# A change to a kernel

A Trainium2 kernel in raw Bass. Each change is traced through the code before it is run; then its result is given, and at the end why.

## The inputs

From the reference program:

~~~python
kernel_name = 'mk_prb_d1_jaxref_r4_d9dd17'
~~~

The reference program's inputs, by name, type and shape:

~~~text
L0_attn_x: float32 [8, 1024, 256]
L0_attn_Wq: float32 [256, 256]
L0_attn_Wk: float32 [128, 256]
L0_attn_Wv: float32 [128, 256]
L0_attn_Wo: float32 [256, 256]
L0_attn_bo: float32 [256]
L0_ffn_weight_q: int8 [256, 256]
L0_ffn_weight_scale: float32 [256]
L0_ffn_bias: float32 [256]
~~~

## The kernel

This version passes the check below. Parts that the changes do not touch are left out, as marked.

~~~python
from contextlib import ExitStack
import numpy as np
import concourse.bass as bass
import concourse.mybir as mybir
from concourse.alu_op_type import AluOpType as ALU
F32 = mybir.dt.float32
BF16 = mybir.dt.bfloat16
I8 = mybir.dt.int8
I32 = mybir.dt.int32
ACT = mybir.ActivationFunctionType
AX_X = mybir.AxisListType.X
P = 128
BATCH, SEQ, EMBED = 8, 1024, 256
HEADS, KV_HEADS, HEAD_DIM = 16, 8, 16
GROUP = HEADS // KV_HEADS
TOKENS = BATCH * SEQ
TILES = TOKENS // P
UNITS = BATCH * KV_HEADS
BLOCKS = SEQ // P
HALF = SEQ // 2
EC = EMBED // P
PARTS = 3
QK_CHUNKS = 3
STRIP = 32
STRIPS = P // STRIP
PAIRS = ((3, 0, 0, 0, 1), (2, 1, 0, 0, 1), (1, 2, 0, 0, 0))
SPLIT_ROWS = sum(p[0] for p in PAIRS) * HEAD_DIM
ALIBI_ROWS = 3 * BLOCKS
ROW_K = SPLIT_ROWS + ALIBI_ROWS
MAX_ROWS = 2
COL_K = ROW_K + MAX_ROWS
V_COLS = 32
MAXIMA = MAX_ROWS * GROUP * BLOCKS
LN_EPS = 1e-5
Q_EPS = 1e-6
Q_MAX = 127.0
ROUND = 12582912.0
SCALE = HEAD_DIM ** -0.5
PREP_AHEAD = 11
X_AHEAD = PREP_AHEAD + 3
NORMED = 3
SCALES = 4
OUT_BEHIND = 9
BANKS = 3
RING = 32
TURN = 32
QUARTER = SEQ // 4
PBUFS = 4
SETS = 4
SLOTS = 2 * BLOCKS
def flags_of(u):
    return dict(
        turns=u + PREP_AHEAD < TILES,
        made=0 < u and u - 1 + PREP_AHEAD < TILES,
        normed=u + 1 + PREP_AHEAD < TILES,
        stats=u + 2 + PREP_AHEAD < TILES,
        prev=u > 0,
        proj=u >= OUT_BEHIND,
        next_x=u + X_AHEAD < TILES,
        next_att=u + 1 >= OUT_BEHIND,
        row_heads=max(0, min(GROUP, UNITS - 1 - u)),
        row_set=u + 3 < UNITS,
        last=u == UNITS - 1,
    )
def ring_places():
    places = {}
    for u in range(UNITS):
        f = flags_of(u)
        for c in range(BLOCKS):
            items = [(u, c, e, h) for e in range(GROUP) for h in range(2)]
            if c == 1:
                items += [(u, "outputs")] * (f["made"] or f["proj"])
                items += [(u, "turns")] * f["turns"] + [(u, "qkv")] * f["made"]
            if c == 5 and not f["last"]:
                items.insert(3, (u, "maxima"))
            for item in items:
                places[item] = len(places)
    return places
PLACE = ring_places()
SET_LOADS = (1 + GROUP) * len(PAIRS) + 1
WHOLE_SET = SET_LOADS + 1
def alibi_rows():
    tok = np.arange(SEQ)
    block, inside = tok // P, tok % P
    onehot = (block[None, :] == np.arange(BLOCKS)[:, None]).astype(np.float64)
    far = np.arange(BLOCKS)[:, None] - block[None, :]
    q = np.stack([2.0 ** -(1 + e) * np.concatenate([onehot, onehot, onehot * inside])
                  for e in range(GROUP)], 1)
    one = np.concatenate([-float(P) * abs(far), np.sign(far) * inside[None, :], -np.sign(far) * 1.0])
    k = np.stack([np.concatenate([4.0 ** -g * one, np.ones((MAX_ROWS, SEQ))])
                  for g in range(KV_HEADS)])
    dist = -abs(np.arange(P)[:, None] - np.arange(P)[None, :]).astype(np.float64)
    d = np.stack([np.concatenate([2.0 ** -(GROUP * g + e + 1) * dist for e in range(GROUP)], 1)
                  for g in range(KV_HEADS)])
    return [a.astype(np.dtype("bfloat16")) for a in (q, k, d)]
def build(nc, x, wqk_t, wv_t, wo_t, w8_t, w_scale, bias_attn, bias_lin, q_alibi, k_alibi, diag,
          eye, parts_dram, att_dram, out):
    ctx = ExitStack()
    with ctx:
        def sb(name, shape, dt=F32):
            return ctx.enter_context(nc.sbuf_tensor(name, shape, dt))
        def sem(name):
            return ctx.enter_context(nc.semaphore(name))
# ... lines 104 to 111 left out
        eye_f = sb("eye_f", [P, P])
        eye_b = sb("eye_b", [P, P], BF16)
        half_pow = sb("half_pow", [P, 1])
        base = sb("base", [P, RING, EMBED])
        stats = sb("stats", [P, 2, 6])
        mean_var = sb("mean_var", [P, 2, 2])
        rstd = sb("rstd", [P, 2, 2])
        xn = sb("xn", [P, NORMED, EMBED])
        amax = sb("amax", [P, 2, 1])
        xscale = sb("xscale", [P, SCALES, 1])
        xinv = sb("xinv", [P, SCALES, 1])
        xround = sb("xround", [P, EMBED])
        xq = sb("xq", [P, 2, EMBED], BF16)
        xn_t = sb("xn_t", [P, 2, EC, P])
        xq_t = sb("xq_t", [P, 2, EC, P], BF16)
# ... lines 127 to 130 left out
        proj = sb("proj", [P, 2, EMBED])
# ... lines 132 to 148 left out
        ps_row = [ctx.enter_context(nc.psum_tensor(f"ps_row{i}", [P, SEQ], F32)) for i in range(2)]
        ps_ring = [ctx.enter_context(nc.psum_tensor(f"ps_ring{i}", [P, HALF], F32))
                   for i in range(BANKS)]
        ps_pv = ctx.enter_context(nc.psum_tensor("ps_pv", [P, HALF], F32))
        early = [(ps_row[i][:, 0:HALF], ps_row[i][:, HALF:SEQ]) for i in range(2)]
        def ring_bank(*item):
            return ps_ring[PLACE[item] % BANKS][:, :]
        def max_turn(bank):
            return bank.bitcast(BF16)[0:MAXIMA, 0:P]
        def xq_turn(bank):
            return bank.bitcast(BF16)[:, 2 * EMBED:3 * EMBED]
        def turned_blocks():
            return pv_turned[:, :].rearrange("p (i k c) -> p i k c", i=2, c=TURN)
        def last_bank(t):
            banks = [ps_row[i][:, h * HALF:(h + 1) * HALF] for i in range(2) for h in range(2)]
            banks += [ps_ring[0], ps_ring[1], ps_pv, ps_ring[2]]
            return banks[t % BLOCKS][:, 0:EMBED]
# ... lines 166 to 170 left out
        w8_ready = sem("w8_ready")
        first_x_loaded = [sem(f"first_x_loaded{i}") for i in range(2)]
        x_loaded = sem("x_loaded")
        stats_ready = sem("stats_ready")
        rstd_ready = sem("rstd_ready")
        xn_ready = sem("xn_ready")
        xscale_ready = sem("xscale_ready")
        xq_ready = sem("xq_ready")
        xn_turned = sem("xn_turned")
        xn_t_ready = sem("xn_t_ready")
        qkv_made = sem("qkv_made")
# ... lines 182 to 187 left out
        xq_turned = sem("xq_turned")
        xq_t_ready = sem("xq_t_ready")
        lin_made = sem("lin_made")
# ... lines 191 to 199 left out
        ring_filled = sem("ring_filled")
        ring_freed = sem("ring_freed")
# ... lines 202 to 217 left out
        CONSTS = 16 * 5
        ALIBI = 16
        def wait(eng, s, value):
            if value > 0:
                eng.wait_ge(s, value)
        def wait_filled(eng, *item):
            eng.wait_ge(ring_filled, PLACE[item] + 1)
        def wait_freed(eng, *item):
            eng.wait_ge(ring_freed, PLACE[item] + 1)
        def wait_xq_turned(eng, t):
            if t >= PREP_AHEAD:
                wait_filled(eng, t - PREP_AHEAD, "turns")
            else:
                wait(eng, xq_turned, t + 1)
        def wait_lin_kept(eng, t):
            u = t - PREP_AHEAD + 1
            if t < PREP_AHEAD:
                wait(eng, lin_scaled, t + 1)
            elif flags_of(u)["proj"]:
                eng.wait_ge(lin_scaled, PREP_AHEAD + u - OUT_BEHIND + 1)
            else:
                wait_freed(eng, u, "outputs")
        def run_units(unit):
            for u in range(UNITS):
                unit(u, flags_of(u))
        def set_count(u, slot, loads):
            return 16 * (WHOLE_SET * ((u - slot) // SETS) + loads)
        def staggered(step):
            for k in range(PREP_AHEAD + 1):
                step(k if k < PREP_AHEAD else None, k - 1 if k else None, k % 2)
        block = ctx.enter_context(nc.Block())
        @block.sync
        def _(sp):
            def load_x(t):
                sp.dma_start(base[:, t % RING, :],
                             x[bass.ds(t * P, P), :]).then_inc(x_loaded, 16)
            def store_parts(t, par):
                wait(sp, low_ready, t + 1)
                sp.dma_start(parts_dram.rearrange("p m (c t) -> p (m c) t", c=QK_CHUNKS)[
                    :, :, bass.ds(t * P, P)],
                    parts[:, par, :, :].rearrange("p m (c n) -> p (m c) n", n=P)).then_inc(
                        parts_stored[par], 16)
            def wait_parts(tiles, par):
                wait(sp, parts_stored[0], 16 * ((tiles + par) // 2))
                wait(sp, parts_stored[1], 16 * ((tiles - par) // 2))
            def load_set(u, slot):
                g, tok = u % KV_HEADS, (u // KV_HEADS) * SEQ
                def rows(dst, chunk, row, pick):
                    at = 0
                    for n, q_part, q_step, k_part, k_step in PAIRS:
                        part, step = (q_part, q_step) if pick == "q" else (k_part, k_step)
                        src = parts_dram[bass.ds(row, HEAD_DIM), part:part + (n if step else 1),
                                         bass.ds(chunk * TOKENS + tok, SEQ)]
                        if not step:
                            src = src.broadcast_to([HEAD_DIM, n, SEQ])
                        sp.dma_start(dst[at:at + n * HEAD_DIM, :], src).then_inc(
                            set_loaded[slot], 16)
                        at += n * HEAD_DIM
                pairs = KV_HEADS // (QK_CHUNKS - 1)
                rows(k_set[:, slot, :], QK_CHUNKS - 1, g * HEAD_DIM, "k")
                for e in range(GROUP):
                    rows(q_set[:, slot, e, :], g // pairs, (g % pairs * GROUP + e) * HEAD_DIM, "q")
                sp.dma_start(k_set[SPLIT_ROWS:COL_K, slot, :],
                             k_alibi[bass.ds(g, 1), :, :].rearrange("a r s -> (a r) s")).then_inc(
                                 set_loaded[slot], 16)
            def place_max(u, slot):
                if u == 0:
                    sp.wait_ge(max_t_ready, 1)
                else:
                    wait_freed(sp, u - 1, "maxima")
                sp.dma_start(q_set[ROW_K:COL_K, slot, :, :].rearrange(
                    "m e (a r) -> m (e a) r", r=P),
                    neg_max_t[:, :]).then_inc(set_loaded[slot], 16)
            def store_att(u):
                wait(sp, att_unit_ready, u + 1)
                for e in range(GROUP):
                    dst = att_dram[bass.ds((u % KV_HEADS * GROUP + e) * HEAD_DIM, HEAD_DIM),
                                   bass.ds(u // KV_HEADS * SEQ, SEQ)]
                    sp.dma_start(dst.rearrange("d (j n) -> j d n", n=QUARTER),
                                 att_unit[e * P // GROUP:(e + 1) * P // GROUP, :]).then_inc(
                                     att_stored, 16)
            def load_att_t(t, par):
                wait(sp, att_stored, 16 * GROUP * (t // BLOCKS + 1) * BLOCKS)
                if t >= 2:
                    wait_filled(sp, t - 2 + OUT_BEHIND, "outputs")
                sp.dma_start(att_t[:, par, :, :], att_dram[:, bass.ds(t * P, P)].rearrange(
                    "(c p) n -> p c n", p=P)).then_inc(att_t_loaded[par], 16)
# ... lines 305 to 315 left out
            for dst, src in ((wscale, w_scale), (bias, bias_attn), (bias2, bias_lin)):
                sp.dma_start(dst[:, :], src.unsqueeze(0).broadcast_to([P, EMBED])).then_inc(
                    consts_loaded, 16)
            sp.dma_start(q_set[SPLIT_ROWS:ROW_K, :, :, :].rearrange("r s e n -> r s (e n)"),
                         q_alibi.rearrange("r e n -> r (e n)").unsqueeze(1).broadcast_to(
                             [ALIBI_ROWS, SETS, GROUP * SEQ])).then_inc(alibi_loaded, 16)
            sp.dma_start(near_bias[:, :, :], diag.rearrange("g p n -> p g n")).then_inc(
                near_loaded, 16)
            def next_x(t):
                wait(sp, x_loaded, 16 * (t - X_AHEAD))
                load_x(t)
            for t in range(BLOCKS):
                store_parts(t, t % 2)
            wait_parts(BLOCKS, 0)
            for u in range(3):
                load_set(u, u)
                store_parts(BLOCKS + u, (BLOCKS + u) % 2)
            place_max(0, 0)
            def unit(u, f):
                if f["next_x"]:
                    next_x(u + X_AHEAD)
                if f["prev"]:
                    store_att(u - 1)
                if f["made"]:
                    store_parts(u - 1 + PREP_AHEAD, (u - 1 + PREP_AHEAD) % 2)
                if not f["last"]:
                    place_max(u + 1, (u + 1) % SETS)
                if f["row_set"]:
                    tiles = min(u + PREP_AHEAD, TILES)
                    wait_parts(tiles, tiles % 2)
                    if u > 0:
                        wait_filled(sp, u - 1, BLOCKS - 1, GROUP - 1, 1)
                    load_set(u + 3, (u + 3) % SETS)
                if f["next_att"]:
                    load_att_t(u + 1 - OUT_BEHIND, (u + 1 - OUT_BEHIND) % 2)
                if f["proj"]:
                    store_out(u - OUT_BEHIND, (u - OUT_BEHIND) % 2)
            def store_out(t, par):
                wait(sp, out_ready, t + 1)
                sp.dma_start(out[bass.ds(t * P, P), :], out_tile[:, par, :]).then_inc(
                    out_stored[par], 16)
# ... lines 357 to 371 left out
        def _(pool):
            pool.memset(half_pow[:, :], -0.5).then_inc(consts_made, 1)
            pool.memset(v_unit[:, :, :, HEAD_DIM + 1:V_COLS], 0.0).then_inc(consts_made, 1)
            pool.memset(v_unit[:, :, :, HEAD_DIM:HEAD_DIM + 1], 1.0).then_inc(consts_made, 1)
            pool.wait_ge(consts_made, 3)
            def find_rstd(t, par):
                wait(pool, stats_ready, 2 * (t + 1))
                wait(pool, xn_ready, t - 1)
                pool.tensor_scalar(rstd[:, par, 0:1], mean_var[:, par, 1:2], LN_EPS, 1.0, ALU.add,
                                   ALU.mult).then_inc(rstd_ready, 1)
                wait(pool, rstd_ready, 2 * t + 1)
                pool.tensor_tensor(rstd[:, par, 1:2], rstd[:, par, 0:1], half_pow[:, :],
                                   ALU.pow).then_inc(rstd_ready, 1)
            def find_low(t, par):
                wait(pool, middle_ready, t + 1)
                pool.tensor_tensor(parts[:, par, 2, :], rest[:, par, :], parts[:, par, 1, :],
                                   ALU.subtract).then_inc(low_ready, 1)
            def add_linear(t, par):
                here = base[:, t % RING, :]
                wait_lin_kept(pool, t)
                pool.tensor_tensor(here, here, bias[:, :], ALU.add).then_inc(base_ready, 1)
                wait(pool, base_ready, 2 * t + 1)
                pool.tensor_tensor(here, here, lin[:, par, :], ALU.add).then_inc(base_ready, 1)
            def gather_v(u, par):
                wait(pool, pv_done, BLOCKS * (u - 1))
                src = v_all[:, bass.ds((u // KV_HEADS) % (RING // BLOCKS) * BLOCKS, BLOCKS),
                            bass.ds(u % KV_HEADS * HEAD_DIM, HEAD_DIM)]
                pool.tensor_copy(v_unit[:, par, :, 0:HEAD_DIM], src).then_inc(v_unit_ready, 1)
# ... lines 400 to 413 left out
                find_rstd(t, t % 2)
            gather_v(0, 0)
            pool.wait_ge(near_ready, 1)
            def weigh_near(u, c):
                wait_freed(pool, u, c, GROUP - 1, 1)
                here = probs[:, c % PBUFS, :, c * P:(c + 1) * P]
                pool.tensor_tensor(here, here, near[:, u % KV_HEADS, :].rearrange(
                    "p (e n) -> p e n", e=GROUP), ALU.mult).then_inc(weighted, 1)
            def split_max(u):
                pool.wait_ge(row_max_found, BLOCKS * GROUP * (u + 1))
                if u >= 2:
                    wait_filled(pool, u - 2, "maxima")
                maxima = row_max[:, u % 2, :, :].rearrange("p e a -> p (e a)")
                pool.tensor_copy(neg_max[:, 0, :], maxima).then_inc(max_split, 1)
                pool.wait_ge(max_split, 2 * u + 1)
                pool.tensor_tensor(neg_max[:, 1, :], maxima, neg_max[:, 0, :],
                                   ALU.subtract).then_inc(max_split, 1)
            def round_scaled(t):
                pool.wait_ge(xscale_ready, 3 * (t + 1))
                pool.wait_ge(xq_ready, 2 * t)
                pool.tensor_scalar(xround[:, :], xn[:, t % NORMED, :], xinv[:, t % SCALES, :],
                                   ROUND, ALU.mult, ALU.add).then_inc(xq_ready, 1)
            def keep_rounded(t):
                pool.wait_ge(xq_ready, 2 * t + 1)
                wait_xq_turned(pool, t - 2)
                pool.tensor_scalar(xq[:, t % 2, :], xround[:, :], -ROUND, Q_MAX, ALU.add,
                                   ALU.min).then_inc(xq_ready, 1)
            def split_high(t):
                wait_freed(pool, t - PREP_AHEAD + 1, "qkv")
                wait(pool, parts_stored[t % 2], 16 * (t // 2))
                pool.tensor_copy(parts[:, t % 2, 0, :], qk[:, t % 2, :]).then_inc(high_ready, 1)
                pool.wait_ge(high_ready, t + 1)
                pool.tensor_tensor(rest[:, t % 2, :], qk[:, t % 2, :], parts[:, t % 2, 0, :],
                                   ALU.subtract).then_inc(rest_ready, 1)
            def split_middle(t):
                pool.wait_ge(rest_ready, t + 1)
                pool.tensor_copy(parts[:, t % 2, 1, :], rest[:, t % 2, :]).then_inc(
                    middle_ready, 1)
                find_low(t, t % 2)
            def weigh_linear(t):
                wait_lin_kept(pool, t)
                pool.tensor_tensor(lin[:, t % 2, :], lin[:, t % 2, :], wscale[:, :],
                                   ALU.mult).then_inc(lin_weighted, 1)
                pool.wait_ge(lin_weighted, t - PREP_AHEAD + 1)
                add_linear(t, t % 2)
            def finish(t):
                wait_freed(pool, t + OUT_BEHIND, "outputs")
                pool.wait_ge(base_ready, 2 * (t + 1))
                wait(pool, out_stored[t % 2], 16 * (t // 2))
                pool.tensor_tensor(out_tile[:, t % 2, :], proj[:, t % 2, :], base[:, t % RING, :],
                                   ALU.add).then_inc(out_ready, 1)
            def unit(u, f):
                t = u + PREP_AHEAD
                for c in range(BLOCKS):
                    weigh_near(u, c)
                    if c == 1 and f["made"]:
                        split_high(t - 1)
                    if c == 2 and f["made"]:
                        split_middle(t - 1)
                    if c == 3 and f["normed"]:
                        round_scaled(t + 1)
                    if c == 3 and not f["last"]:
                        split_max(u + 1)
                    if c == 4 and f["normed"]:
                        keep_rounded(t + 1)
                    if c == 4 and f["proj"]:
                        finish(u - OUT_BEHIND)
                    if c == 5 and f["made"]:
                        weigh_linear(t - 1)
                    if c == 5 and not f["last"]:
                        pool.wait_ge(v_kept, ((u + 1) // KV_HEADS + 1) * BLOCKS)
                        gather_v(u + 1, (u + 1) % 2)
                    if c == 6 and f["stats"]:
                        find_rstd(t + 2, t % 2)
            run_units(unit)
        @block.vector
        def _(dve):
            def x_at(t):
                return base[:, t % RING, :]
            def find_stats(t, par):
                wait(dve, rstd_ready, 2 * (t - 1))
                dve.bn_stats(stats[:, par, :], x_at(t)).then_inc(stats_ready, 1)
                wait(dve, stats_ready, 2 * t + 1)
                dve.bn_aggr(mean_var[:, par, :], stats[:, par, :]).then_inc(stats_ready, 1)
            def normalise(t, par):
                dve.wait_ge(stats_ready, 2 * t + 2)
                dve.wait_ge(rstd_ready, 2 * (t + 1))
                wait(dve, xq_ready, 2 * (t - NORMED + 1))
                wait(dve, xn_turned, t - NORMED + 1)
                dve.tensor_scalar(xn[:, t % NORMED, :], x_at(t), mean_var[:, par, 0:1],
                                  rstd[:, par, 1:2], ALU.subtract, ALU.mult).then_inc(xn_ready, 1)
            def find_largest(t, par):
                dve.wait_ge(xn_ready, t + 1)
                dve.tensor_reduce(amax[:, par, :], xn[:, t % NORMED, :], AX_X, ALU.max,
                                  apply_absolute_value=True).then_inc(xscale_ready, 1)
            def find_scale(t, par):
                dve.wait_ge(xscale_ready, 3 * t + 1)
                if t >= SCALES:
                    wait_lin_kept(dve, t - SCALES)
                dve.tensor_scalar(xscale[:, t % SCALES, :], amax[:, par, :], Q_EPS, 1.0 / Q_MAX, ALU.max,
                                  ALU.mult).then_inc(xscale_ready, 1)
                dve.wait_ge(xscale_ready, 3 * t + 2)
                dve.reciprocal(xinv[:, t % SCALES, :], xscale[:, t % SCALES, :]).then_inc(xscale_ready, 1)
            def quantise(t, par):
                dve.wait_ge(xscale_ready, 3 * (t + 1))
                wait(dve, xq_ready, 2 * t)
                dve.tensor_scalar(xround[:, :], xn[:, t % NORMED, :], xinv[:, t % SCALES, :], ROUND, ALU.mult,
                                  ALU.add).then_inc(xq_ready, 1)
                dve.wait_ge(xq_ready, 2 * t + 1)
                wait(dve, xq_turned, t - 1)
                dve.tensor_scalar(xq[:, par, :], xround[:, :], -ROUND, Q_MAX, ALU.add,
                                  ALU.min).then_inc(xq_ready, 1)
            def find_rest(t, par, bank):
                dve.wait_ge(high_ready, t + 1)
                wait(dve, low_ready, t - 1)
                dve.tensor_tensor(rest[:, par, :], bank[:, 0:QK_CHUNKS * P], parts[:, par, 0, :],
                                  ALU.subtract).then_inc(rest_ready, 1)
# ... lines 531 to 568 left out
            def split_first_max():
# ... lines 570 to 573 left out
                dve.tensor_tensor(neg_max[:, 1, :], maxima, neg_max[:, 0, :],
                                  ALU.subtract).then_inc(max_split, 1)
            t = PREP_AHEAD
            find_stats(t, t % 2)
            normalise(t, t % 2)
            find_largest(t, t % 2)
            find_scale(t, t % 2)
            quantise(t, t % 2)
            find_stats(t + 1, (t + 1) % 2)
            for e in range(GROUP):
                for qb in range(BLOCKS):
# ... lines 585 to 588 left out
            def turn_pv(u):
                dve.wait_ge(pv_done, BLOCKS * (u + 1))
                wait(dve, norm_done, u)
                dve.transpose(pv_turned[:, :], ps_pv[:, :]).then_inc(pv_read, 1)
# ... lines 593 to 608 left out
            def turn_back(u):
                dve.wait_ge(norm_done, u + 1)
                wait(dve, att_stored, 16 * GROUP * u)
                dve.transpose(att_unit[:, :], att_normed[:, :]).then_inc(att_unit_ready, 1)
            def unit(u, f):
                t = u + PREP_AHEAD
                for c in range(BLOCKS):
                    for i in (2 * c, 2 * c + 1):
                        if i < BLOCKS and f["row_heads"] >= 1:
                            reduce_block(u + 1, (u + 1) % 2, 1, i)
                        if i >= BLOCKS and f["row_heads"] >= 2:
                            reduce_block(u + 2, u % 2, 0, i - BLOCKS)
                        if i == 2 and f["prev"]:
                            turn_pv(u - 1)
                    if c == 1 and f["prev"]:
                        find_rsum(u - 1)
                        norm(u - 1)
                    if c == 1 and f["normed"]:
                        normalise(t + 1, (t + 1) % 2)
                        find_largest(t + 1, (t + 1) % 2)
                        find_scale(t + 1, (t + 1) % 2)
                    if c == 1 and f["stats"]:
                        wait(dve, x_loaded, 16 * (t + 2 - X_AHEAD + 1))
                        find_stats(t + 2, t % 2)
                    if c == 1 and f["prev"]:
                        turn_back(u - 1)
# ... lines 635 to 645 left out
        def _(act):
            def keep_xn_t(t, bank):
                act.wait_ge(xn_turned, t + 1)
                wait(act, qkv_made, t - 1)
                act.activation(xn_t[:, t % 2, :, :].rearrange("p c n -> p (c n)"), bank[:, 0:EMBED],
                               ACT.Copy).then_inc(xn_t_ready, 1)
# ... lines 652 to 658 left out
            def find_middle(t, par):
                act.wait_ge(rest_ready, t + 1)
                act.activation(parts[:, par, 1, :], rest[:, par, :], ACT.Copy).then_inc(
                    middle_ready, 1)
            def keep_xq_t(t, bank):
                act.wait_ge(xq_turned, t + 1)
                wait(act, lin_made, t - 1)
                act.activation(xq_t[:, t % 2, :, :].rearrange("p c n -> p (c n)"),
                               bank.bitcast(BF16)[:, 0:EMBED], ACT.Copy).then_inc(xq_t_ready, 1)
# ... lines 668 to 677 left out
            def keep_first_max():
                act.wait_ge(max_turned, 1)
                act.activation(neg_max_t[:, :], max_turn(ps_ring[0][:, :]),
                               ACT.Copy).then_inc(max_t_ready, 1)
# ... lines 682 to 692 left out
            def keep_qkv_whole(u):
                t, bank = u + PREP_AHEAD - 1, ring_bank(u, "qkv")
                wait_filled(act, u, "qkv")
                act.activation(v_all[:, t % RING, :], bank[:, QK_CHUNKS * P:], ACT.Copy).then_inc(
                    v_kept, 1)
                act.wait_ge(low_ready, t - 1)
                act.activation(qk[:, t % 2, :], bank[:, 0:QK_CHUNKS * P], ACT.Copy).then_inc(
                    ring_freed, 1)
            def keep_outputs(u, f):
                bank = ring_bank(u, "outputs")
                wait_filled(act, u, "outputs")
                if f["made"]:
                    t = u + PREP_AHEAD - 1
                    act.wait_ge(base_ready, 2 * (t - 1))
                    act.activation(lin[:, t % 2, :], bank[:, 0:EMBED], ACT.Copy,
                                   scale=xscale[:, t % SCALES, :]).then_inc(
                                       lin_scaled if f["proj"] else ring_freed, 1)
                if f["proj"]:
                    done = u - OUT_BEHIND
                    wait(act, out_ready, done - 1)
                    act.activation(proj[:, done % 2, :], bank[:, EMBED:2 * EMBED],
                                   ACT.Copy).then_inc(ring_freed, 1)
            def keep_turns(u):
                t, bank = u + PREP_AHEAD, ring_bank(u, "turns")
                wait_filled(act, u, "turns")
                act.activation(xn_t[:, t % 2, :, :].rearrange("p c n -> p (c n)"), bank[:, 0:EMBED],
                               ACT.Copy).then_inc(xn_t_ready, 1)
                act.activation(xq_t[:, t % 2, :, :].rearrange("p c n -> p (c n)"), xq_turn(bank),
                               ACT.Copy).then_inc(ring_freed, 1)
            def keep_maxima(u):
                wait_filled(act, u, "maxima")
                act.wait_ge(set_loaded[u % SETS], set_count(u, u % SETS, WHOLE_SET))
                act.activation(neg_max_t[:, :], max_turn(ring_bank(u, "maxima")),
                               ACT.Copy).then_inc(ring_freed, 1)
            def unit(u, f):
                for c in range(BLOCKS):
                    for e in range(GROUP):
                        for h in range(2):
                            if (c, e, h) == (5, 1, 1) and not f["last"]:
                                keep_maxima(u)
                            exps(u, c, e, h)
                    if c == 1:
                        if f["made"] or f["proj"]:
                            keep_outputs(u, f)
                        if f["turns"]:
                            keep_turns(u)
                        if f["made"]:
                            keep_qkv_whole(u)
            act.wait_ge(qkv_made, PREP_AHEAD)
            act.wait_ge(lin_made, PREP_AHEAD)
            run_units(unit)
        @block.tensor
        def _(pe):
# ... lines 746 to 805 left out
            def turn_max(u, bank):
                pe.wait_ge(max_split, 2 * (u + 1))
                return pe.transpose(max_turn(bank), neg_max[:, :, :].rearrange("p m a -> p (m a)"),
                                    eye_b[:, :])
            def wait_row_set(u, slot):
                pe.wait_ge(set_loaded[slot], set_count(u, slot, SET_LOADS))
# ... lines 812 to 824 left out
            def take_bank(*item):
                wait(pe, ring_freed, PLACE[item] - BANKS + 1)
                return ring_bank(*item)
# ... lines 828 to 849 left out
            def qkv_whole(u):
                t, bank = u + PREP_AHEAD - 1, take_bank(u, "qkv")
                pe.wait_ge(xn_t_ready, t + 1)
                for m in range(QK_CHUNKS):
                    for c in range(EC):
                        pe.matmul(bank[:, m * P:(m + 1) * P], wqk[:, c, m * P:(m + 1) * P],
                                  xn_t[:, t % 2, c, :], start=(c == 0), stop=(c == EC - 1))
                for c in range(EC):
                    mm = pe.matmul(bank[:, QK_CHUNKS * P:], xn_t[:, t % 2, c, :], wv[:, c, :],
                                   start=(c == 0), stop=(c == EC - 1))
                mm.then_inc(ring_filled, 1)
            def outputs(u, f):
                bank = take_bank(u, "outputs")
                if f["made"]:
                    t = u + PREP_AHEAD - 1
                    wait_freed(pe, u - 1, "turns")
                    for c in range(EC):
                        mm = pe.matmul(bank[:, 0:EMBED], xq_t[:, t % 2, c, :], w8[:, c, :],
                                       start=(c == 0), stop=(c == EC - 1))
                if f["proj"]:
                    done = u - OUT_BEHIND
                    pe.wait_ge(att_t_loaded[done % 2], 16 * (done // 2 + 1))
                    for c in range(EC):
                        mm = pe.matmul(bank[:, EMBED:2 * EMBED], att_t[:, done % 2, c, :],
                                       wo[:, c, :], start=(c == 0), stop=(c == EC - 1))
                mm.then_inc(ring_filled, 1)
            def turns(u):
                t, bank = u + PREP_AHEAD, take_bank(u, "turns")
                pe.wait_ge(xn_ready, t + 1)
                for c in range(EC):
                    mm = pe.transpose(bank[:, c * P:(c + 1) * P],
                                      xn[:, t % NORMED, c * P:(c + 1) * P], eye_f[:, :])
                mm.then_inc(xn_turned, 1)
                pe.wait_ge(xq_ready, 2 * (t + 1))
                for c in range(EC):
                    mm = pe.transpose(xq_turn(bank)[:, c * P:(c + 1) * P],
                                      xq[:, t % 2, c * P:(c + 1) * P], eye_b[:, :])
                mm.then_inc(ring_filled, 1)
            def unit(u, f):
                for c in range(BLOCKS):
                    if c == 0:
                        pe.wait_ge(set_loaded[u % SETS], set_count(u, u % SETS, WHOLE_SET))
                    col_half(u, c, 0, 0)
                    col_half(u, c, 0, 1)
                    ahead_row_block(u, f, 2 * c)
                    col_half(u, c, 1, 0)
                    if c == 5 and not f["last"]:
                        turn_max(u + 1, take_bank(u, "maxima")).then_inc(ring_filled, 1)
                    if c >= 2:
                        pv_block(u, u % 2, c - 2)
                    elif f["prev"]:
                        pv_block(u - 1, (u - 1) % 2, BLOCKS - 2 + c)
                    col_half(u, c, 1, 1)
                    ahead_row_block(u, f, 2 * c + 1)
                    if c == 1:
                        if f["made"] or f["proj"]:
                            outputs(u, f)
                        if f["turns"]:
                            turns(u)
                        if f["made"]:
                            qkv_whole(u)
            run_units(unit)
# ... lines 912 to 935 left out
def kernel(**inputs):
    import concourse.bacc as bacc
    from concourse.bass_utils import run_bass_kernel_spmd
    def arr(name):
        return np.asarray(inputs[name])
    q_al, k_al, dg = alibi_rows()
    arrays = {
        "x": np.ascontiguousarray(arr("L0_attn_x").reshape(TOKENS, EMBED)),
        "wqk_t": np.ascontiguousarray(
            np.concatenate([arr("L0_attn_Wq"), arr("L0_attn_Wk")], 0).T),
        "wv_t": np.ascontiguousarray(arr("L0_attn_Wv").T),
        "wo_t": np.ascontiguousarray(arr("L0_attn_Wo").T),
# ... lines 948 to 957 left out
    aps = [nc.dram_tensor(n, a.shape, mybir.dt.from_np(a.dtype), kind="ExternalInput").ap()
           for n, a in arrays.items()]
    parts_dram = nc.dram_tensor("parts_dram", (P, PARTS, QK_CHUNKS * TOKENS), BF16).ap()
    att_dram = nc.dram_tensor("att_dram", (EMBED, TOKENS), F32).ap()
    out = nc.dram_tensor("out", (TOKENS, EMBED), F32, kind="ExternalOutput").ap()
    build(nc, *aps, parts_dram, att_dram, out)
    r = run_bass_kernel_spmd(nc, [arrays], core_ids=[0])
    return r.results[0]["out"].reshape(BATCH, SEQ, EMBED)
~~~

## The check

Each version is built for the chip and then run in the instruction-level simulator with its race detector on. The run must end, and the outputs must be finite and agree with the reference within bounds. A version can fail by a data race, a semaphore race, a deadlock, NaN or inf, wrong values, a read of memory that it has not written, or a refusal by the build. The simulator fills memory that was never written with NaN and refuses most reads of bytes that still belong to an earlier tile.

## Change 1, to the kernel above

~~~diff
--- before.py
+++ after.py
@@ -39,6 +39,8 @@
 PREP_AHEAD = 11
 X_AHEAD = PREP_AHEAD + 3
 NORMED = 3
+TOKEN = 4
+MEAN, VAR, RSTD, XINV = range(TOKEN)
 SCALES = 4
 OUT_BEHIND = 9
 BANKS = 3
@@ -50,7 +52,7 @@
 SLOTS = 2 * BLOCKS
 def flags_of(u):
     return dict(
-        turns=u + PREP_AHEAD < TILES,
+        turned=u + PREP_AHEAD < TILES,
         made=0 < u and u - 1 + PREP_AHEAD < TILES,
         normed=u + 1 + PREP_AHEAD < TILES,
         stats=u + 2 + PREP_AHEAD < TILES,
@@ -70,7 +72,7 @@
             items = [(u, c, e, h) for e in range(GROUP) for h in range(2)]
             if c == 1:
                 items += [(u, "outputs")] * (f["made"] or f["proj"])
-                items += [(u, "turns")] * f["turns"] + [(u, "qkv")] * f["made"]
+                items += [(u, "qkv")] * f["made"]
             if c == 5 and not f["last"]:
                 items.insert(3, (u, "maxima"))
             for item in items:
@@ -93,8 +95,8 @@
     d = np.stack([np.concatenate([2.0 ** -(GROUP * g + e + 1) * dist for e in range(GROUP)], 1)
                   for g in range(KV_HEADS)])
     return [a.astype(np.dtype("bfloat16")) for a in (q, k, d)]
-def build(nc, x, wqk_t, wv_t, wo_t, w8_t, w_scale, bias_attn, bias_lin, q_alibi, k_alibi, diag,
-          eye, parts_dram, att_dram, out):
+def build(nc, x, x_t, wqk_t, wv_t, wo_t, w8_t, w_scale, bias_attn, bias_lin, q_alibi, k_alibi, diag,
+          eye, parts_dram, token_dram, att_dram, out):
     ctx = ExitStack()
     with ctx:
         def sb(name, shape, dt=F32):
@@ -114,12 +116,14 @@
         half_pow = sb("half_pow", [P, 1])
         base = sb("base", [P, RING, EMBED])
         stats = sb("stats", [P, 2, 6])
-        mean_var = sb("mean_var", [P, 2, 2])
-        rstd = sb("rstd", [P, 2, 2])
+        token = sb("token", [P, SCALES, TOKEN])
+        token_b = sb("token_b", [P, 2, P, TOKEN])
+        var = sb("var", [P, 2])
         xn = sb("xn", [P, NORMED, EMBED])
         amax = sb("amax", [P, 2, 1])
         xscale = sb("xscale", [P, SCALES, 1])
-        xinv = sb("xinv", [P, SCALES, 1])
+        xt = sb("xt", [P, SCALES, EC, P])
+        xt_step = sb("xt_step", [P, 2, EC, P])
         xround = sb("xround", [P, EMBED])
         xq = sb("xq", [P, 2, EMBED], BF16)
         xn_t = sb("xn_t", [P, 2, EC, P])
@@ -171,6 +175,12 @@
         w8_ready = sem("w8_ready")
         first_x_loaded = [sem(f"first_x_loaded{i}") for i in range(2)]
         x_loaded = sem("x_loaded")
+        xt_loaded = [sem(f"xt_loaded{i}") for i in range(2)]
+        token_stored = sem("token_stored")
+        token_loaded = [sem(f"token_loaded{i}") for i in range(2)]
+        xt_shifted = sem("xt_shifted")
+        xt_scaled = sem("xt_scaled")
+        xt_rounded = sem("xt_rounded")
         stats_ready = sem("stats_ready")
         rstd_ready = sem("rstd_ready")
         xn_ready = sem("xn_ready")
@@ -224,11 +234,6 @@
             eng.wait_ge(ring_filled, PLACE[item] + 1)
         def wait_freed(eng, *item):
             eng.wait_ge(ring_freed, PLACE[item] + 1)
-        def wait_xq_turned(eng, t):
-            if t >= PREP_AHEAD:
-                wait_filled(eng, t - PREP_AHEAD, "turns")
-            else:
-                wait(eng, xq_turned, t + 1)
         def wait_lin_kept(eng, t):
             u = t - PREP_AHEAD + 1
             if t < PREP_AHEAD:
@@ -321,6 +326,24 @@
                              [ALIBI_ROWS, SETS, GROUP * SEQ])).then_inc(alibi_loaded, 16)
             sp.dma_start(near_bias[:, :, :], diag.rearrange("g p n -> p g n")).then_inc(
                 near_loaded, 16)
+            def load_xt(t):
+                if t >= PREP_AHEAD + SCALES:
+                    sp.wait_ge(xt_shifted, t - SCALES - PREP_AHEAD + 1)
+                sp.dma_start(xt[:, t % SCALES, :, :], x_t[:, t * P:(t + 1) * P].rearrange(
+                    "(c p) n -> p c n", p=P)).then_inc(xt_loaded[t % 2], 16)
+            def store_token(t):
+                sp.wait_ge(xscale_ready, 3 * (t + 1))
+                if t >= PREP_AHEAD + 1:
+                    sp.wait_ge(token_stored, 16 * (t - PREP_AHEAD))
+                sp.dma_start(token_dram[t, :, :],
+                             token[:, t % SCALES, :]).then_inc(token_stored, 16)
+            def load_token(t):
+                sp.wait_ge(token_stored, 16 * (t - PREP_AHEAD + 1))
+                if t >= PREP_AHEAD + 2:
+                    sp.wait_ge(xt_scaled, t - 2 - PREP_AHEAD + 1)
+                sp.dma_start(token_b[:, t % 2, :, :].rearrange("p n j -> p (n j)"),
+                             token_dram[t:t + 1, :, :].rearrange("a n j -> a (n j)").broadcast_to(
+                                 [P, TOKEN * P])).then_inc(token_loaded[t % 2], 16)
             def next_x(t):
                 wait(sp, x_loaded, 16 * (t - X_AHEAD))
                 load_x(t)
@@ -330,12 +353,20 @@
             for u in range(3):
                 load_set(u, u)
                 store_parts(BLOCKS + u, (BLOCKS + u) % 2)
+            for t in (PREP_AHEAD, PREP_AHEAD + 1):
+                load_xt(t)
+            store_token(PREP_AHEAD)
+            load_token(PREP_AHEAD)
             place_max(0, 0)
             def unit(u, f):
                 if f["next_x"]:
                     next_x(u + X_AHEAD)
+                if f["stats"]:
+                    load_xt(u + 2 + PREP_AHEAD)
                 if f["prev"]:
                     store_att(u - 1)
+                if f["normed"]:
+                    store_token(u + 1 + PREP_AHEAD)
                 if f["made"]:
                     store_parts(u - 1 + PREP_AHEAD, (u - 1 + PREP_AHEAD) % 2)
                 if not f["last"]:
@@ -346,6 +377,8 @@
                     if u > 0:
                         wait_filled(sp, u - 1, BLOCKS - 1, GROUP - 1, 1)
                     load_set(u + 3, (u + 3) % SETS)
+                if f["normed"]:
+                    load_token(u + 1 + PREP_AHEAD)
                 if f["next_att"]:
                     load_att_t(u + 1 - OUT_BEHIND, (u + 1 - OUT_BEHIND) % 2)
                 if f["proj"]:
@@ -377,11 +410,11 @@
             def find_rstd(t, par):
                 wait(pool, stats_ready, 2 * (t + 1))
                 wait(pool, xn_ready, t - 1)
-                pool.tensor_scalar(rstd[:, par, 0:1], mean_var[:, par, 1:2], LN_EPS, 1.0, ALU.add,
-                                   ALU.mult).then_inc(rstd_ready, 1)
+                pool.tensor_scalar(var[:, par:par + 1], token[:, t % SCALES, VAR:VAR + 1], LN_EPS,
+                                   1.0, ALU.add, ALU.mult).then_inc(rstd_ready, 1)
                 wait(pool, rstd_ready, 2 * t + 1)
-                pool.tensor_tensor(rstd[:, par, 1:2], rstd[:, par, 0:1], half_pow[:, :],
-                                   ALU.pow).then_inc(rstd_ready, 1)
+                pool.tensor_tensor(token[:, t % SCALES, RSTD:RSTD + 1], var[:, par:par + 1],
+                                   half_pow[:, :], ALU.pow).then_inc(rstd_ready, 1)
             def find_low(t, par):
                 wait(pool, middle_ready, t + 1)
                 pool.tensor_tensor(parts[:, par, 2, :], rest[:, par, :], parts[:, par, 1, :],
@@ -414,6 +447,9 @@
                 find_rstd(t, t % 2)
             gather_v(0, 0)
             pool.wait_ge(near_ready, 1)
+            pool.wait_ge(xq_ready, 2 * PREP_AHEAD)
+            pool.wait_ge(qkv_made, PREP_AHEAD)
+            pool.wait_ge(lin_made, PREP_AHEAD)
             def weigh_near(u, c):
                 wait_freed(pool, u, c, GROUP - 1, 1)
                 here = probs[:, c % PBUFS, :, c * P:(c + 1) * P]
@@ -428,16 +464,38 @@
                 pool.wait_ge(max_split, 2 * u + 1)
                 pool.tensor_tensor(neg_max[:, 1, :], maxima, neg_max[:, 0, :],
                                    ALU.subtract).then_inc(max_split, 1)
-            def round_scaled(t):
-                pool.wait_ge(xscale_ready, 3 * (t + 1))
-                pool.wait_ge(xq_ready, 2 * t)
-                pool.tensor_scalar(xround[:, :], xn[:, t % NORMED, :], xinv[:, t % SCALES, :],
-                                   ROUND, ALU.mult, ALU.add).then_inc(xq_ready, 1)
+            def over_chunks(t, what):
+                return token_b[:, t % 2, :, what].unsqueeze(1).broadcast_to([P, EC, P])
+            def shift_turned(t):
+                n = t - PREP_AHEAD
+                pool.wait_ge(xt_loaded[t % 2], 16 * (n // 2 + 1))
+                pool.wait_ge(token_loaded[t % 2], 16 * (n // 2 + 1))
+                wait(pool, xt_scaled, n)
+                pool.tensor_tensor(xt_step[:, 0, :, :], xt[:, t % SCALES, :, :],
+                                   over_chunks(t, MEAN), ALU.subtract).then_inc(xt_shifted, 1)
+                pool.wait_ge(xt_shifted, n + 1)
+                if n >= 2:
+                    wait_filled(pool, n - 1, "qkv")
+                pool.tensor_tensor(xn_t[:, t % 2, :, :], xt_step[:, 0, :, :],
+                                   over_chunks(t, RSTD), ALU.mult).then_inc(xn_t_ready, 1)
+            def scale_turned(t):
+                pool.wait_ge(xn_t_ready, t + 1)
+                wait(pool, xt_rounded, t - PREP_AHEAD)
+                pool.tensor_tensor(xt_step[:, 1, :, :], xn_t[:, t % 2, :, :],
+                                   over_chunks(t, XINV), ALU.mult).then_inc(xt_scaled, 1)
+            def round_turned(t):
+                pool.wait_ge(xt_scaled, t - PREP_AHEAD + 1)
+                wait(pool, xq_t_ready, t)
+                pool.tensor_scalar(xround[:, :], xt_step[:, 1, :, :].rearrange("p c n -> p (c n)"),
+                                   Q_MAX, ROUND, ALU.min, ALU.add).then_inc(xt_rounded, 1)
             def keep_rounded(t):
-                pool.wait_ge(xq_ready, 2 * t + 1)
-                wait_xq_turned(pool, t - 2)
-                pool.tensor_scalar(xq[:, t % 2, :], xround[:, :], -ROUND, Q_MAX, ALU.add,
-                                   ALU.min).then_inc(xq_ready, 1)
+                n = t - PREP_AHEAD
+                pool.wait_ge(xt_rounded, n + 1)
+                if n >= 2:
+                    wait_filled(pool, n - 1, "outputs")
+                pool.tensor_scalar(xq_t[:, t % 2, :, :].rearrange("p c n -> p (c n)"),
+                                   xround[:, :], -ROUND, -Q_MAX - 1, ALU.add,
+                                   ALU.max).then_inc(xq_t_ready, 1)
             def split_high(t):
                 wait_freed(pool, t - PREP_AHEAD + 1, "qkv")
                 wait(pool, parts_stored[t % 2], 16 * (t // 2))
@@ -466,18 +524,18 @@
                 t = u + PREP_AHEAD
                 for c in range(BLOCKS):
                     weigh_near(u, c)
+                    if c == 0 and f["turned"]:
+                        shift_turned(t)
                     if c == 1 and f["made"]:
                         split_high(t - 1)
                     if c == 2 and f["made"]:
                         split_middle(t - 1)
-                    if c == 3 and f["normed"]:
-                        round_scaled(t + 1)
                     if c == 3 and not f["last"]:
                         split_max(u + 1)
-                    if c == 4 and f["normed"]:
-                        keep_rounded(t + 1)
-                    if c == 4 and f["proj"]:
-                        finish(u - OUT_BEHIND)
+                    if c == 3 and f["turned"]:
+                        scale_turned(t)
+                    if c == 4 and f["turned"]:
+                        round_turned(t)
                     if c == 5 and f["made"]:
                         weigh_linear(t - 1)
                     if c == 5 and not f["last"]:
@@ -485,6 +543,10 @@
                         gather_v(u + 1, (u + 1) % 2)
                     if c == 6 and f["stats"]:
                         find_rstd(t + 2, t % 2)
+                    if c == 6 and f["turned"]:
+                        keep_rounded(t)
+                    if c == 7 and f["proj"]:
+                        finish(u - OUT_BEHIND)
             run_units(unit)
         @block.vector
         def _(dve):
@@ -494,14 +556,18 @@
                 wait(dve, rstd_ready, 2 * (t - 1))
                 dve.bn_stats(stats[:, par, :], x_at(t)).then_inc(stats_ready, 1)
                 wait(dve, stats_ready, 2 * t + 1)
-                dve.bn_aggr(mean_var[:, par, :], stats[:, par, :]).then_inc(stats_ready, 1)
+                if t >= PREP_AHEAD + SCALES:
+                    dve.wait_ge(token_stored, 16 * (t - SCALES - PREP_AHEAD + 1))
+                dve.bn_aggr(token[:, t % SCALES, MEAN:VAR + 1], stats[:, par, :]).then_inc(stats_ready, 1)
             def normalise(t, par):
                 dve.wait_ge(stats_ready, 2 * t + 2)
                 dve.wait_ge(rstd_ready, 2 * (t + 1))
-                wait(dve, xq_ready, 2 * (t - NORMED + 1))
-                wait(dve, xn_turned, t - NORMED + 1)
-                dve.tensor_scalar(xn[:, t % NORMED, :], x_at(t), mean_var[:, par, 0:1],
-                                  rstd[:, par, 1:2], ALU.subtract, ALU.mult).then_inc(xn_ready, 1)
+                wait(dve, xq_ready, 2 * min(t - NORMED + 1, PREP_AHEAD))
+                wait(dve, xn_turned, min(t - NORMED + 1, PREP_AHEAD))
+                dve.tensor_scalar(xn[:, t % NORMED, :], x_at(t),
+                                  token[:, t % SCALES, MEAN:MEAN + 1],
+                                  token[:, t % SCALES, RSTD:RSTD + 1], ALU.subtract,
+                                  ALU.mult).then_inc(xn_ready, 1)
             def find_largest(t, par):
                 dve.wait_ge(xn_ready, t + 1)
                 dve.tensor_reduce(amax[:, par, :], xn[:, t % NORMED, :], AX_X, ALU.max,
@@ -513,11 +579,11 @@
                 dve.tensor_scalar(xscale[:, t % SCALES, :], amax[:, par, :], Q_EPS, 1.0 / Q_MAX, ALU.max,
                                   ALU.mult).then_inc(xscale_ready, 1)
                 dve.wait_ge(xscale_ready, 3 * t + 2)
-                dve.reciprocal(xinv[:, t % SCALES, :], xscale[:, t % SCALES, :]).then_inc(xscale_ready, 1)
+                dve.reciprocal(token[:, t % SCALES, XINV:XINV + 1], xscale[:, t % SCALES, :]).then_inc(xscale_ready, 1)
             def quantise(t, par):
                 dve.wait_ge(xscale_ready, 3 * (t + 1))
                 wait(dve, xq_ready, 2 * t)
-                dve.tensor_scalar(xround[:, :], xn[:, t % NORMED, :], xinv[:, t % SCALES, :], ROUND, ALU.mult,
+                dve.tensor_scalar(xround[:, :], xn[:, t % NORMED, :], token[:, t % SCALES, XINV:XINV + 1], ROUND, ALU.mult,
                                   ALU.add).then_inc(xq_ready, 1)
                 dve.wait_ge(xq_ready, 2 * t + 1)
                 wait(dve, xq_turned, t - 1)
@@ -578,7 +644,6 @@
             normalise(t, t % 2)
             find_largest(t, t % 2)
             find_scale(t, t % 2)
-            quantise(t, t % 2)
             find_stats(t + 1, (t + 1) % 2)
             for e in range(GROUP):
                 for qb in range(BLOCKS):
@@ -712,13 +777,6 @@
                     wait(act, out_ready, done - 1)
                     act.activation(proj[:, done % 2, :], bank[:, EMBED:2 * EMBED],
                                    ACT.Copy).then_inc(ring_freed, 1)
-            def keep_turns(u):
-                t, bank = u + PREP_AHEAD, ring_bank(u, "turns")
-                wait_filled(act, u, "turns")
-                act.activation(xn_t[:, t % 2, :, :].rearrange("p c n -> p (c n)"), bank[:, 0:EMBED],
-                               ACT.Copy).then_inc(xn_t_ready, 1)
-                act.activation(xq_t[:, t % 2, :, :].rearrange("p c n -> p (c n)"), xq_turn(bank),
-                               ACT.Copy).then_inc(ring_freed, 1)
             def keep_maxima(u):
                 wait_filled(act, u, "maxima")
                 act.wait_ge(set_loaded[u % SETS], set_count(u, u % SETS, WHOLE_SET))
@@ -734,8 +792,6 @@
                     if c == 1:
                         if f["made"] or f["proj"]:
                             keep_outputs(u, f)
-                        if f["turns"]:
-                            keep_turns(u)
                         if f["made"]:
                             keep_qkv_whole(u)
             act.wait_ge(qkv_made, PREP_AHEAD)
@@ -862,7 +918,7 @@
                 bank = take_bank(u, "outputs")
                 if f["made"]:
                     t = u + PREP_AHEAD - 1
-                    wait_freed(pe, u - 1, "turns")
+                    pe.wait_ge(xq_t_ready, t + 1)
                     for c in range(EC):
                         mm = pe.matmul(bank[:, 0:EMBED], xq_t[:, t % 2, c, :], w8[:, c, :],
                                        start=(c == 0), stop=(c == EC - 1))
@@ -872,18 +928,6 @@
                     for c in range(EC):
                         mm = pe.matmul(bank[:, EMBED:2 * EMBED], att_t[:, done % 2, c, :],
                                        wo[:, c, :], start=(c == 0), stop=(c == EC - 1))
-                mm.then_inc(ring_filled, 1)
-            def turns(u):
-                t, bank = u + PREP_AHEAD, take_bank(u, "turns")
-                pe.wait_ge(xn_ready, t + 1)
-                for c in range(EC):
-                    mm = pe.transpose(bank[:, c * P:(c + 1) * P],
-                                      xn[:, t % NORMED, c * P:(c + 1) * P], eye_f[:, :])
-                mm.then_inc(xn_turned, 1)
-                pe.wait_ge(xq_ready, 2 * (t + 1))
-                for c in range(EC):
-                    mm = pe.transpose(xq_turn(bank)[:, c * P:(c + 1) * P],
-                                      xq[:, t % 2, c * P:(c + 1) * P], eye_b[:, :])
                 mm.then_inc(ring_filled, 1)
             def unit(u, f):
                 for c in range(BLOCKS):
@@ -904,8 +948,6 @@
                     if c == 1:
                         if f["made"] or f["proj"]:
                             outputs(u, f)
-                        if f["turns"]:
-                            turns(u)
                         if f["made"]:
                             qkv_whole(u)
             run_units(unit)
@@ -941,6 +983,7 @@
     q_al, k_al, dg = alibi_rows()
     arrays = {
         "x": np.ascontiguousarray(arr("L0_attn_x").reshape(TOKENS, EMBED)),
+        "x_t": np.ascontiguousarray(arr("L0_attn_x").reshape(TOKENS, EMBED).T),
         "wqk_t": np.ascontiguousarray(
             np.concatenate([arr("L0_attn_Wq"), arr("L0_attn_Wk")], 0).T),
         "wv_t": np.ascontiguousarray(arr("L0_attn_Wv").T),
@@ -958,8 +1001,9 @@
     aps = [nc.dram_tensor(n, a.shape, mybir.dt.from_np(a.dtype), kind="ExternalInput").ap()
            for n, a in arrays.items()]
     parts_dram = nc.dram_tensor("parts_dram", (P, PARTS, QK_CHUNKS * TOKENS), BF16).ap()
+    token_dram = nc.dram_tensor("token_dram", (TILES, P, TOKEN), F32).ap()
     att_dram = nc.dram_tensor("att_dram", (EMBED, TOKENS), F32).ap()
     out = nc.dram_tensor("out", (TOKENS, EMBED), F32, kind="ExternalOutput").ap()
-    build(nc, *aps, parts_dram, att_dram, out)
+    build(nc, *aps, parts_dram, token_dram, att_dram, out)
     r = run_bass_kernel_spmd(nc, [arrays], core_ids=[0])
     return r.results[0]["out"].reshape(BATCH, SEQ, EMBED)
~~~

### Trace

1. The hunks in order.
- `TOKEN`, `MEAN..XINV`: field indices 0 to 3.
- `turned` replaces `turns`, and the ring loses its "turns" item, so `PLACE` shifts for all users.
- `build` gains `x_t` and `token_dram`.
- `token` [P,4,4], `token_b` [P,2,P,4], `var`, `xt` [P,4,2,128] and `xt_step` replace `mean_var`, `rstd` and `xinv`.
- New semaphores: `xt_loaded[2]`, `token_stored`, `token_loaded[2]`, `xt_shifted`, `xt_scaled`, `xt_rounded`.
- `wait_xq_turned` goes.
- SP: `load_xt`, `store_token`, `load_token`, with calls before and inside `unit`.
- Pool: `find_rstd` uses `token`/`var`; three start waits; `shift_turned`, `scale_turned`, `round_turned`, a new `keep_rounded`; `finish` moves to c=7.
- DVE: `bn_aggr`, `normalise` and `reciprocal` use `token`; `quantise(11)` goes.
- ACT: `keep_turns` goes. PE: `turns` goes, and `outputs` waits on `xq_t_ready`.
- Host: `x_t` and `token_dram` are made.

2. Ring. `take_bank`, `wait_filled` and `wait_freed` all index `PLACE`. PE at c=1 now issues outputs then qkv, and ACT runs `keep_outputs` then `keep_qkv_whole`. That matches `items += [(u, "qkv")] * f["made"]`. No printed line names "turns" any longer. Closed.

3. `token` slots. For t=15, slot 3 was tile 11's. Is the store of tile 11 over? `dve.wait_ge(token_stored, 16 * (t - SCALES - PREP_AHEAD + 1))` asks for 16, the whole first store. Pool's RSTD write at t comes after `stats_ready` 2(t+1), hence after that wait, and `wait(pool, xn_ready, t - 1)` covers `normalise(t-4)`. XINV is written later on DVE itself. All four fields exist before the store: `xscale_ready` 3(t+1) follows the reciprocal, which follows `normalise`, which waited for RSTD. Closed.

4. `token_stored` increments. Can two stores share the count? At t=12 `store_token` waits `16 * (t - PREP_AHEAD)` = 16, so tile 11's store is complete first; at t=30 it waits 304. One is in flight at a time, so every count names one store. Closed.

5. `token_loaded[t % 2]`. Tiles 11 and 13 share index 1. `load_token(13)` waits `xt_scaled >= t - 2 - PREP_AHEAD + 1` = 1. `scale_turned(11)` ran after `shift_turned(11)`, which had waited `token_loaded[1] >= 16`. So the second load is issued only after the first count was consumed. The same wait covers the overwrite of `token_b` slot 1. Closed.

6. `xt_loaded[t % 2]`. The same question: may tiles 11 and 13 be in flight together on index 1? SP issues `load_xt(11)` and `load_xt(12)` before `store_token(PREP_AHEAD)`. Then `load_token(11)` waits `token_stored` 16 and `place_max(0,0)` waits `max_t_ready`. In unit 0, `next_x(14)` waits on 16*0, so no wait is issued, and `load_xt(13)` follows. Its only wait is under `if t >= PREP_AHEAD + SCALES`, that is t >= 15, so none is made. Nothing there depends on `xt_loaded[1]`.

7. The waiter for tile 11 is Pool in unit 0, c=0: `pool.wait_ge(xt_loaded[t % 2], 16 * (n // 2 + 1))`, value 16 with n=0. Pool gets there after `weigh_near(0, 0)`, hence after exps of unit 0, hence after `place_max(0, 0)`. SP may have issued `load_xt(13)` by then. Both DMAs add 16 in pieces to `xt_loaded[1]`, so 16 can be made up partly from tile 13's pieces. The Trainium skill's DMA page says exactly this: two DMAs in flight on one semaphore let a wait pass before the earlier has fully landed, and completion is not FIFO per issuing engine.

8. Does some other chain show SP that tile 11 has landed? `max_t_ready` comes from the row maxima; `token_stored` is another DMA. The only consumer of `xt_loaded` is `shift_turned`, whose result is `xt_shifted`. None reaches SP before `load_xt(13)`. So no closing line.

9. A middle trip: u=20 issues `load_xt(33)`, n=22, which waits `xt_shifted >= 33 - 4 - 11 + 1` = 19, so shift of n=18 is done. The previous load on index 1 is tile 31, n=20, issued in unit 18. Its shift is in Pool's unit 20, and only `xt_shifted` 21 would show it. So tiles 31 and 33 are again open together, and the wait for 16*11 = 176 can be met by either. At u=50, `load_xt(63)` waits 49 while tile 61 (n=50) is unproven. The pattern repeats for the run. The slot itself is safe: 33 % 4 = 1 differs from 31 % 4 = 3, and tile 29's shift is covered. The fault is the shared count, with a possible early read of `xt` behind it.

10. Pool chain. `xn_t` overwrite for n=2: `wait_filled(pool, 1, "qkv")` covers tile 11, slot 1. n=0 and 1 rest on `qkv_made` 11. `xq_t` has `wait_filled(pool, n - 1, "outputs")` and `lin_made`. `xt_step[:,0]` is rewritten after `xt_scaled >= n`, which implies the multiply finished; `xt_step[:,1]` after `xt_rounded >= n`. `xround` passes from DVE by `xq_ready` 22, later by `xq_t_ready >= t`. Pool touches only SBUF. Closed.

11. Counts on shared semaphores. `xn_t_ready` has 11 ACT increments, then Pool's; the `qkv_made` wait orders them. `xq_t_ready` is ordered by `lin_made`. `normalise` caps at `min(..., PREP_AHEAD)`, which matches 22 and 11 final values.

12. Values. min(127), +ROUND, −ROUND, max(−128) yields the same integers, since |scaled| is at most about 127. `x_t` with `(c p) n -> p c n` gives embed in partitions, as the transposes did.

13. Deadlock. In unit u, `load_token(u+12)` needs `xt_scaled` u, from Pool unit u−1; `store_token` needs DVE unit u c=1, whose RSTD came at Pool unit u−1 c=6. Tile u+11 is shifted in Pool unit u, after `load_token` of SP unit u−1. `outputs` at u needs `keep_rounded` of unit u−1. `finish` at c=7 precedes `store_out` of the same unit. No cycle in the printed lines; `exps`, `col_half` and `project` are left out.

14. Weighing. One fault stands: `xt_loaded[par]` is raised by two unordered DMAs while Pool waits on the earlier one's count, from the first unit on and on the code's own ordering. A stale `xt` read is only a possible follow-up. The forecast is that the check reports a semaphore race on `xt_loaded`.

Verdict before the run: it fails with a semaphore race (chance of passing: 8 in 100).

### Result

The version passed the check. It also gave the right result on a Trainium2 chip.

## Why change 1 passed

A near version was refused by the build:

~~~text
ValueError: Your last dimension for token_dram ap.ap=[[1, 128], [128, 4]] isn't contiguous! This results in O(n) DMAs for 1 element each. Fix or silence with `dma_start(..., allow_slow_non_contiguous=True)` or `with nc.allow_non_contiguous_dma(reason=...)`, which add [1, 1] padding
  line 1007, in kernel: build(nc, *aps, parts_dram, token_dram, att_dram, out)
  line 254, in build: @block.sync
  line 358, in _: store_token(PREP_AHEAD)
  line 338, in store_token: sp.dma_start(token_dram[t, :, :].rearrange("j n -> n j"),
~~~

From that version to this one:

~~~diff
--- before.py
+++ after.py
@@ -118,5 +118,5 @@
         stats = sb("stats", [P, 2, 6])
         token = sb("token", [P, SCALES, TOKEN])
-        token_b = sb("token_b", [P, 2, TOKEN, P])
+        token_b = sb("token_b", [P, 2, P, TOKEN])
         var = sb("var", [P, 2])
         xn = sb("xn", [P, NORMED, EMBED])
@@ -336,5 +336,5 @@
                 if t >= PREP_AHEAD + 1:
                     sp.wait_ge(token_stored, 16 * (t - PREP_AHEAD))
-                sp.dma_start(token_dram[t, :, :].rearrange("j n -> n j"),
+                sp.dma_start(token_dram[t, :, :],
                              token[:, t % SCALES, :]).then_inc(token_stored, 16)
             def load_token(t):
@@ -342,6 +342,6 @@
                 if t >= PREP_AHEAD + 2:
                     sp.wait_ge(xt_scaled, t - 2 - PREP_AHEAD + 1)
-                sp.dma_start(token_b[:, t % 2, :, :].rearrange("p j n -> p (j n)"),
-                             token_dram[t:t + 1, :, :].rearrange("a j n -> a (j n)").broadcast_to(
+                sp.dma_start(token_b[:, t % 2, :, :].rearrange("p n j -> p (n j)"),
+                             token_dram[t:t + 1, :, :].rearrange("a n j -> a (n j)").broadcast_to(
                                  [P, TOKEN * P])).then_inc(token_loaded[t % 2], 16)
             def next_x(t):
@@ -466,5 +466,5 @@
                                    ALU.subtract).then_inc(max_split, 1)
             def over_chunks(t, what):
-                return token_b[:, t % 2, what, :].unsqueeze(1).broadcast_to([P, EC, P])
+                return token_b[:, t % 2, :, what].unsqueeze(1).broadcast_to([P, EC, P])
             def shift_turned(t):
                 n = t - PREP_AHEAD
@@ -1002,5 +1002,5 @@
            for n, a in arrays.items()]
     parts_dram = nc.dram_tensor("parts_dram", (P, PARTS, QK_CHUNKS * TOKENS), BF16).ap()
-    token_dram = nc.dram_tensor("token_dram", (TILES, TOKEN, P), F32).ap()
+    token_dram = nc.dram_tensor("token_dram", (TILES, P, TOKEN), F32).ap()
     att_dram = nc.dram_tensor("att_dram", (EMBED, TOKENS), F32).ap()
     out = nc.dram_tensor("out", (TOKENS, EMBED), F32, kind="ExternalOutput").ap()
~~~

The likeliest break was the store of `token` to DRAM. SBUF holds four fields side by side per token. The near version laid `token_dram` out as `(TILES, TOKEN, P)` and stored through `.rearrange("j n -> n j")`. The message prints that pattern, `[[1, 128], [128, 4]]`: a last step of 128, one element per DMA, refused by the builder's check. `(TILES, P, TOKEN)` with `token_dram[t, :, :],` makes each token's four floats one run. `token_b` and `over_chunks` follow the layout, so the stride of four falls on Pool's SBUF read instead.

The near run says nothing of `xt_loaded`. There the likely closure is `sp.wait_ge(token_stored, 16 * (t - PREP_AHEAD + 1))`. SP issues `load_xt(11)`, then `store_token(11)`, then waits for 16 before it reaches `load_xt(13)`. The Trainium skill's DMA page says a semaphore increment lands only after every earlier write from its SDMA engine. The store's 128 rows should use all 16 engines, as does the load, so the full count means tile 11 landed. Likewise, unit 18 issues `load_xt(31)`, then store 30, and waits for 320, before unit 20's `load_xt(33)`. How the detector models this is not printed; the chip's right result is one run.

The trace in hindsight. Step 8 went wrong: "`token_stored` is another DMA". It assumed that another DMA's count tells nothing of `load_xt(11)`. The page denies FIFO completion, with a later k = 1 DMA after a k = 16 one as its example; the same paragraph orders the increment after all earlier writes of its engine. `store_token(11)` is later than `load_xt(11)`, spans 128 rows, and `load_token(11)` waits for its full 16.

Step 7 quoted only half of that page and let tiles 11 and 13 be in flight together. Step 9's "only `xt_shifted` 21 would show it" falls too: `load_token(30)` waits for 320 in unit 18. The same holds at the end: `load_xt(61)` in unit 48 is followed there by `load_token(60)`, which waits for 800, before `load_xt(63)`. Step 14's "two unordered DMAs" repeats the error of step 8, and the forecast of a semaphore race rests on it.

No step asked whether the `token_dram` patterns keep a contiguous last dimension, the one place the near run proves fragile. Steps 3 to 5 stand.

To carry over. When alternate loads share a semaphore, check whether the issuer has, in between, waited for the full count of a later DMA of its own that, like the loads, uses all 16 engines. When a new DRAM scratch layout is added, check that each DMA's last dimension is contiguous on both sides.
